# A change to a kernel

A Trainium2 kernel in raw Bass. Each change is traced through the code before it is run; then its result is given, and at the end why.

## The inputs

From the reference program:

~~~python
kernel_name = 'mk_audio_tower_d2_tok_audfeat512_r4_128af0'
~~~

The reference program's inputs, by name, type and shape:

~~~text
x: float32 [64, 125, 128]
L0_tok_Wl: float32 [124, 128]
L0_tok_bl: float32 [124]
L0_tok_bias: float32 [128]
L0_tok_Wc: float32 [512, 128, 31]
L0_tok_bc: float32 [512]
L0_tok_W2: float32 [128, 512]
L0_tok_b2: float32 [128]
L0_attn_wq: complex64 [8, 16, 16]
L0_attn_wk: complex64 [8, 16, 16]
L0_attn_wv: complex64 [8, 16, 16]
L0_attn_w1: complex64 [128, 128]
L0_attn_w2: complex64 [128, 128]
L0_attn_gn_scale: float32 [128]
L0_attn_gn_bias: float32 [128]
L0_ffn_Wg: float32 [128, 8]
L0_ffn_W1: float32 [8, 128, 512]
L0_ffn_b1: float32 [8, 512]
L0_ffn_W2: float32 [8, 512, 128]
L0_ffn_b2: float32 [8, 128]
L1_attn_Wq: float32 [128, 512]
L1_attn_Wkv: float32 [128, 1024]
L1_attn_Wo: float32 [512, 128]
L1_attn_mu: float32 [2, 8, 64]
L1_attn_gamma: float32 [128]
L1_attn_beta: float32 [128]
L1_ffn_gate_w: float32 [128, 16]
L1_ffn_gate_b: float32 [16]
L1_ffn_shared_w1: float32 [128, 192]
L1_ffn_shared_b1: float32 [192]
L1_ffn_shared_w2: float32 [96, 128]
L1_ffn_shared_b2: float32 [128]
L1_ffn_shared_act: float32 [5]
L1_ffn_expert_w1: float32 [16, 128, 192]
L1_ffn_expert_b1: float32 [16, 192]
L1_ffn_expert_w2: float32 [16, 96, 128]
L1_ffn_expert_b2: float32 [16, 128]
L1_ffn_expert_act: float32 [16, 5]
~~~

## The kernel

This version passes the check below. Parts that the changes do not touch are left out, as marked.

~~~python
import math
from contextlib import ExitStack
import numpy as np
import concourse.bass as bass
from concourse import mybir
F32 = mybir.dt.float32
F32R = mybir.dt.float32r
U32 = mybir.dt.uint32
ALU = mybir.AluOpType
ACT = mybir.ActivationFunctionType
AX = mybir.AxisListType
NB, T, C = 64, 125, 128
# ... lines 13 to 15 left out
NO = HID // 128
S = T - KT + 1
SP = S + 1
GB = 4
NG = NB // GB
N = GB * SP
WIDE = 512
RH, RD = 8, 16
E0, F0 = 8, 512
NF = F0 // 128
AH, AD = 8, 64
NHP = AH * AD // 128
E1, FI = 16, 96
BLK = 128
MAXB, PERE = 2 * NB * SP // BLK + E1 - 1, NB * SP // BLK
NSLOT = BLK * (E1 * PERE + MAXB + 1)
ROW = C + 2
LN_EPS = 1e-5
SELU_SCALE, SELU_ALPHA = 1.0507009873554805, 1.6732632423543772
MASKED = -3.0e38
NFQ = (T - 1) // 2
NF2 = 2 * NFQ + 1
def clear(nc, signals):
    with nc.Block() as block:
        @block.gpsimd
        def _(pool):
            clear_runs(pool, signals)
def clear_runs(pool, signals):
    numbers = sorted(signal.num for signal in signals)
    starts = [n for n in numbers if n - 1 not in numbers]
    ends = [n + 1 for n in numbers if n + 1 not in numbers]
    for first, end in zip(starts, ends):
        pool.sem_clear(range(first, end))
def phase_token_mixer(nc, sems, w, hT, ident):
    signals = []
    with ExitStack() as ctx:
        def sb(name, shape, dt=F32):
            return ctx.enter_context(nc.sbuf_tensor("a_" + name, shape, dt))
        def pb(name):
            return ctx.enter_context(nc.psum_tensor("a_" + name, [128, 512], F32))
        def sem(name):
            signals.append(sems.enter_context(nc.semaphore("a_" + name)))
            return signals[-1]
        QD = GB * HK
        PITCH = 128
        BS = 3
        WS = 3
        MPC = 8
        MPO = 128 // 4
        BANKS = [(0, 7)] + [(7 + 8 * i, min(15 + 8 * i, NF2)) for i in range(15)]
        NBK = len(BANKS)
        AHEAD = 4
        ZW, ZR = 8, 8
        EARLY, HELD = (6, 4, 4), 4
        V = sb("V", [128, NF2, 128])
        R = sb("R", [128, NFQ, 3 * NB])
        R0 = sb("R0", [128, NB])
        raw = [sb(f"raw{s}", [128, MPC, 128]) for s in range(WS)]
        dft_t = sb("dft_t", [T, NF2])
        dft_k = sb("dft_k", [128, NF2])
        idft = sb("idft", [NF2, SP])
        wl = sb("wl", [128, HK * KT])
        w2 = sb("w2", [128, NO, 128])
        vec = sb("vec", [128, NO + 2])
        bias_dc = sb("bias_dc", [128, 1])
        ln_alpha = sb("ln_alpha", [128, 1])
        mask = sb("mask", [T, HK * KT])
        blm = sb("blm", [T, HK * KT])
        tap_max = sb("tap_max", [T, QD])
        tap_sum = sb("tap_sum", [T, QD])
        tap_inv = sb("tap_inv", [T, QD])
        work = sb("work", [128, 13760])
        at = [0]
        def carve(rows, *shape):
            size = math.prod(shape)
            piece = work[0:rows, at[0]:at[0] + size]
            at[0] += size
            if len(shape) == 2:
                return piece.rearrange("p (a b) -> p a b", a=shape[0])
            return piece
        band = [carve(128, QD, PITCH) for s in range(BS)]
        wgt = [carve(128, QD, PITCH) for s in range(2)]
        prob = carve(T, QD, KT)
        x_tok = [carve(128, GB, C) for s in range(2)]
        x_T = [carve(C, GB, T) for s in range(2)]
# ... lines 101 to 107 stand in the diff
        z = [carve(128, GB * SP) for s in range(2)]
        p_log = pb("p_log")
        p_A = [pb("p_A0"), pb("p_A1")]
        p_V = [pb(f"p_V{r}") for r in range(4)]
        p_y = pb("p_y")
        p_out = p_log
        s_first, s_dft, s_late = sem("const_first"), sem("const_dft"), sem("const_late")
        s_xt, s_xtok = [sem("xT_in0"), sem("xT_in1")], [sem("xtok_in0"), sem("xtok_in1")]
        s_raw = [sem(f"raw_in{s}") for s in range(WS)]
        s_zero, s_blm, s_vec = sem("zeroed"), sem("blm"), sem("bias_dc")
        s_log, s_logc, s_max, s_shift, s_prob, s_sum, s_inv, s_wgt = (
            sem("logits"), sem("logits_copied"), sem("tap_max"), sem("shifted"), sem("prob"), sem("tap_sum"),
            sem("tap_inv"), sem("weights"))
        s_bw, s_br = [sem(f"band_written{s}") for s in range(BS)], [sem(f"band_read{s}") for s in range(BS)]
# ... lines 122 to 134 stand in the diff
            return scratch[s * 128 * row:(s + 1) * 128 * row].rearrange("(t a) -> t a", a=row)
        def skewed(s):
            first = s * 128 * row + HALF
            return scratch[first:first + 128 * (row - 1)].rearrange("(t a) -> t a", a=row - 1)
        def flat(ap):
            return ap.rearrange("t q k -> t (q k)")
        BIAS, B2 = NO, NO + 1
        PER, NSET = 4, NO * MPO // 4
        CHUNK = MPO // PER
        def beside_bank(o, i):
            if o == 0 or i % 2 == 0 or EARLY[o - 1] + i // 2 >= NG - HELD:
                return None
            return NG * (o - 1) + EARLY[o - 1] + i // 2
        def beside_weights(o, late):
            k = NG * o + late - (CHUNK - EARLY[o])
            return k if k >= 0 else None
        def landed(k):
            constant = k // NBK + 1 if k % ZW == 0 else 0
            return 16 * (k // ZW + 1 + constant)
        def copied(v):
            late = max(v - CHUNK, 0)
            return 2 * late, 4 * min(v, CHUNK) + 2 * late
        def vecs(j):
            return vec[:, j:j + 1]
        block = ctx.enter_context(nc.Block())
        @block.sync
        def _(sp):
            def load_xT(g):
                if g >= 2:
                    sp.wait_ge(s_log, g - 1)
                sp.dma_start(x_T[g % 2], w["xT"][:, g * GB:(g + 1) * GB, :]).then_inc(s_xt[g % 2], 16)
            def load_xtok(g):
                if g >= 2:
                    sp.wait_ge(s_ymm, GB * (g - 1))
                sp.dma_start(x_tok[g % 2], w["x_tok"][:, g * GB:(g + 1) * GB, :]).then_inc(s_xtok[g % 2], 16)
            def load_raw(i):
                if i >= WS:
                    sp.wait_ge(s_vmm, MPC // PER * (i - WS + 1))
                sp.dma_start(raw[i % WS][:, :, :], w["Wc"][:, i * MPC:(i + 1) * MPC, :]).then_inc(s_raw[i % WS], 16)
            def write_band(g):
                sp.wait_ge(s_wgt, g + 1)
                if g >= BS:
                    sp.wait_ge(s_br[g % BS], 16 * (g // BS))
                sp.dma_start(written(g % BS), flat(wgt[g % 2])).then_inc(s_bw[g % BS], 16)
            def read_band(g):
                sp.wait_ge(s_bw[g % BS], 16 * (g // BS + 1))
                if g >= BS:
                    sp.wait_ge(s_gmm, GB * (g - BS + 1))
                sp.dma_start(flat(band[g % BS])[:, 0:row - 1], skewed(g % BS)).then_inc(s_br[g % BS], 16)
            load_xT(0)
            for dst, src in ((wl[:, :], w["Wl"]), (mask[:, :], w["mask"]), (blm[:, :], w["bl"].partition_broadcast(T))):
                sp.dma_start(dst, src).then_inc(s_first, 16)
            load_xT(1)
            for dst, src in ((dft_t[:, :], w["dft_t"]), (dft_k[:, :], w["dft_k"])):
                sp.dma_start(dst, src).then_inc(s_dft, 16)
            load_raw(0)
            load_xtok(0)
            for dst, src in ((vec[:, :], w["vec"]), (ident[:, :], w["ident"]), (idft[:, :], w["idft"]),
                             (w2[:, :, :], w["W2"])):
                sp.dma_start(dst, src).then_inc(s_late, 16)
            load_xtok(1)
            load_raw(1)
            load_xT(2)
            load_xT(3)
            for g in range(NG):
                if 2 <= g - 2:
                    load_xtok(g - 2)
                write_band(g)
                if g >= 1:
                    read_band(g - 1)
                if g == 2:
                    load_raw(2)
                if 2 <= g and g + 2 < NG:
                    load_xT(g + 2)
                if g == 10:
                    load_raw(3)
            load_xtok(NG - 2)
            read_band(NG - 1)
            load_xtok(NG - 1)
            def write_z(o, i):
                k = NBK * o + i
                first, end = BANKS[i]
                z_out = zs[k % ZW]
                sp.wait_ge(s_zs[i % 2], NBK // 2 * o + i // 2 + 1)
                if i == 0:
                    sp.dma_start(spectra[o % 2][0, :, :], z_out[0:NB, 0, :]).then_inc(s_zw[k % ZW], 16)
                    first, z_out = 1, z_out[:, 1:4, :]
                sp.dma_start(spectra[o % 2][first:end, :, :].rearrange("(f r) b o -> (r b) f o", r=2),
                             z_out[:, 0:(end - first) // 2, :]).then_inc(s_zw[k % ZW], 16)
            def read_z(k):
                o, g = divmod(k, NG)
                if g == 0:
                    for s in range(ZW):
                        sp.wait_ge(s_zw[s], landed(NBK * (o + 1) - ZW + s))
# ... lines 229 to 234 stand in the diff
                for i in range(NBK):
                    write_z(o, i)
                    k = beside_bank(o, i)
                    if k is not None and k + ZR < NG * o:
                        read_z(k + ZR)
                for g in range(ZR if o == 0 else ZR - HELD):
                    read_z(NG * o + g)
                if o < NO - 1:
                    for late in range(CHUNK):
                        if late % 2 == 1 and 4 * o + 7 + late // 2 < NO * MPO // MPC:
                            load_raw(4 * o + 7 + late // 2)
                        if beside_weights(o, late) is not None:
                            read_z(beside_weights(o, late) + ZR)
            for k in range(NG * (NO - 1) + ZR - HELD, NG * NO):
                read_z(k)
        FIRST, DFT, LATE = 16 * 3, 16 * 2, 16 * 4
        @block.gpsimd
        def _(pool):
            nc.gpsimd.memset(flat(wgt[0]), 0.0).then_inc(s_zero, 1)
            nc.gpsimd.memset(flat(wgt[1]), 0.0).then_inc(s_zero, 1)
            nc.gpsimd.memset(ln_alpha[:, :], math.log(SELU_ALPHA)).then_inc(s_zero, 1)
        @block.tensor
        def _(pe):
            def logits(g):
                pe.wait_ge(s_xt[g % 2], 16 * (g // 2 + 1))
                if g >= 1:
                    pe.wait_ge(s_logc, g)
                for n in range(GB):
                    last = nc.tensor.matmul(p_log[0:T, n * HK * KT:(n + 1) * HK * KT], x_T[g % 2][:, n, :], wl[:, :],
                                            start=True, stop=True, skip_group_check=True)
                last.then_inc(s_log, 1)
            def copied_weights(v):
                on_act, on_dve = copied(v)
                if on_act:
                    pe.wait_ge(s_V[0], on_act)
                if on_dve:
                    pe.wait_ge(s_V[1], on_dve)
            def weights(v):
                i = v * PER // MPC
                pe.wait_ge(s_raw[i % WS], 16 * (i // WS + 1))
                copied_weights(v)
                for m in range(PER):
                    for r in range(4):
                        rows = slice(32 * r, 32 * r + KT)
                        last = nc.tensor.matmul(p_V[r][:, m * NF2:(m + 1) * NF2], raw[i % WS][rows, (v * PER + m) % MPC, :],
                                                dft_k[rows, :], start=True, stop=True, skip_group_check=True)
                last.then_inc(s_vmm, 1)
            def spread(g, n):
                b = GB * g + n
                if n == 0:
                    pe.wait_ge(s_br[g % BS], 16 * (g // BS + 1))
                if b >= 2:
                    pe.wait_ge(s_gt, b - 1)
                for h in range(HK):
                    last = nc.tensor.matmul(p_A[b % 2][0:T, h * NF2:(h + 1) * NF2], band[g % BS][0:T, n * HK + h, 0:T],
                                            dft_t[:, :], start=True, stop=True, skip_group_check=True)
                last.then_inc(s_gmm, 1)
            def taps(g, n):
                b = GB * g + n
                pe.wait_ge(s_gt, b + 1)
                if n == 0:
                    pe.wait_ge(s_xtok[g % 2], 16 * (g // 2 + 1))
                    if g >= 1:
                        pe.wait_ge(s_R, g)
                for h in range(HK):
                    last = nc.tensor.matmul(p_y[32 * h:32 * h + 32, n * NF2:(n + 1) * NF2],
                                            x_tok[g % 2][0:T, n, 32 * h:32 * h + 32], gt[b % 2][:, h, :],
                                            start=True, stop=True, skip_group_check=True)
                last.then_inc(s_ymm, 1)
            def product(o, i):
                first, end = BANKS[i]
                if i == 0:
                    copied_weights(CHUNK * (o + 1))
                    pe.wait_ge(s_R, NG)
                if o > 0 or i >= 2:
                    pe.wait_ge(s_zs[i % 2], NBK // 2 * o + i // 2)
                bank = p_A[i % 2]
                j, at = first, 0
                if j == 0:
                    nc.tensor.matmul(bank[0:NB, 0:128], R0[:, :], V[:, 0, :], start=True, stop=True, skip_group_check=True)
                    j, at = 1, 128
                while j < end:
                    f, cols = j // 2, slice(at, at + 128)
                    nc.tensor.matmul(bank[:, cols], R[:, f, 0:2 * NB], V[:, j, :], start=True, stop=False,
                                     skip_group_check=True)
                    last = nc.tensor.matmul(bank[:, cols], R[:, f, NB:3 * NB], V[:, j + 1, :], start=False, stop=True,
                                            skip_group_check=True)
                    j, at = j + 2, at + 128
                last.then_inc(s_zmm, 1)
            def to_time(k):
                pe.wait_ge(s_zr[k % ZR], 16 * (k // ZR + 1))
                if k >= NG * (NO - 1):
                    pe.wait_ge(s_zs[k % 2], NBK // 2 * NO)
                    pe.wait_ge(s_zc, k - 1)
# ... lines 329 to 335 stand in the diff
                pe.wait_ge(s_z, k + 1)
                if k >= 1:
                    pe.wait_ge(s_h, k)
                nc.tensor.matmul(p_out[:, 0:N], w2[:, k // NG, :], z[k % 2], start=True, stop=True).then_inc(s_omm, 1)
            def group(k):
                to_time(k)
                if k >= 2:
                    project(k - 2)
            pe.wait_ge(s_first, FIRST)
            for g in range(AHEAD):
                logits(g)
            pe.wait_ge(s_dft, DFT)
            for g in range(NG):
                spread(g, 0)
                if g > 0:
                    taps(g - 1, 3)
                if g % 2 == 0:
                    weights(g // 2)
                spread(g, 1)
                taps(g, 0)
                if g + AHEAD < NG:
                    logits(g + AHEAD)
                spread(g, 2)
                taps(g, 1)
                spread(g, 3)
                taps(g, 2)
            taps(NG - 1, 3)
            pe.wait_ge(s_late, LATE)
            for o in range(NO):
                for i in range(NBK):
                    product(o, i)
                    if beside_bank(o, i) is not None:
                        group(beside_bank(o, i))
                if o < NO - 1:
                    for v in range(CHUNK):
                        weights(CHUNK * (o + 1) + v)
                        if beside_weights(o, v) is not None:
                            group(beside_weights(o, v))
            for k in range(NG * (NO - 1) - HELD, NG * NO):
                group(k)
            project(NG * NO - 2)
            project(NG * NO - 1)
        @block.scalar
        def _(act):
            def g_out(g, n):
                b = GB * g + n
                act.wait_ge(s_gmm, b + 1)
                if b >= 2:
                    act.wait_ge(s_ymm, b - 1)
                nc.scalar.copy(gt[b % 2], p_A[b % 2][0:T, 0:HK * NF2].rearrange("t (h f) -> t h f", h=HK)).then_inc(s_gt, 1)
            def exps(g):
                act.wait_ge(s_shift, g + 1)
                nc.scalar.activation(prob, prob, ACT.Exp).then_inc(s_prob, 1)
            def spectrum_out(g):
                act.wait_ge(s_ymm, GB * (g + 1))
                if g == 0:
                    act.wait_ge(s_vec, 1)
                y = p_y[:, 0:GB * NF2].rearrange("c (n j) -> c n j", n=GB)
                parts = y[:, :, 1:NF2].rearrange("c n (f r) -> c f n r", r=2)
                at = slice(g * GB, (g + 1) * GB)
                nc.scalar.activation(R0[:, at], y[:, :, 0], ACT.Identity, bias=bias_dc[:, :])
                nc.scalar.copy(R[:, :, g * GB:(g + 1) * GB], parts[:, :, :, 0])
                nc.scalar.copy(R[:, :, NB + g * GB:NB + (g + 1) * GB], parts[:, :, :, 1])
                nc.scalar.mul(R[:, :, 2 * NB + g * GB:2 * NB + (g + 1) * GB], parts[:, :, :, 0], -1.0).then_inc(s_R, 1)
            def weights_out(v, r):
                act.wait_ge(s_vmm, v + 1)
                if v % CHUNK == 0 and r == 0:
                    act.wait_ge(s_zmm, NBK * (v // CHUNK))
                at = 32 * r + v % CHUNK * PER
                nc.scalar.copy(V[:, :, at:at + PER],
                               p_V[r][:, 0:PER * NF2].rearrange("c (o j) -> c j o", o=PER)).then_inc(s_V[0], 1)
            def z_out(o, i):
                first, end = BANKS[i]
                k = NBK * o + i
                act.wait_ge(s_zmm, k + 1)
                if k >= ZW:
                    act.wait_ge(s_zw[k % ZW], landed(k - ZW))
                z_out, bank = zs[k % ZW], p_A[0][:, :].rearrange("p (f o) -> p f o", o=128)
                pairs = slice(0, (end - first) // 2)
                if i == 0:
                    nc.scalar.copy(z_out[0:NB, 0, :], bank[0:NB, 0, :])
                    pairs = slice(1, 4)
                nc.scalar.copy(z_out[:, pairs, :], bank[:, pairs, :]).then_inc(s_zs[0], 1)
            def exp_z(k):
# ... lines 420 to 423 left out
                nc.scalar.activation(zc[g % 2], conv(k)[:, 0:N].rearrange("o (n s) -> o n s", n=GB), ACT.Identity,
# ... lines 425 to 458 left out
        def _(dve):
# ... lines 460 to 486 left out
            def weights_out(v, r):
# ... lines 488 to 492 left out
                nc.vector.tensor_copy(v_out, p_V[r][:, 0:PER * NF2].rearrange("c (o j) -> c j o", o=PER)).then_inc(s_V[1], 1)
# ... lines 494 to 560 left out
        def sem(n):
            signals.append(sems.enter_context(nc.semaphore(f"{name}_{n}")))
            return signals[-1]
# ... lines 564 to 620 left out
def phase_retention_and_first_mixture(nc, own_sems, sems, used, w, hT, ident, slots):
    own, signals = [], []
    with ExitStack() as ctx:
# ... lines 624 to 627 left out
        def sem(name):
            own.append(own_sems.enter_context(nc.semaphore("b_" + name)))
            return own[-1]
# ... lines 631 to 635 left out
        ROWS, FG = 128, NB * SP // WIDE
# ... lines 637 to 717 left out
        lists = nc.dram_tensor("c_share_lists", (2, 2 * WIDE), F32, kind="Internal").ap()
# ... lines 719 to 1294 left out
class Routing:
    N, ROWS, NG, PG, HALVES, RX = WIDE, 128, NB * SP // WIDE, WIDE // NB, 128 // NB, 4
# ... lines 1297 to 1300 left out
        def sem(name):
            signals.append(sems.enter_context(nc.semaphore("r_" + name)))
            return signals[-1]
# ... lines 1304 to 1307 left out
        self.before = sb("before", [128, 128])
# ... lines 1309 to 1378 left out
    def as_tokens(self, ap):
        return ap.rearrange("p (n k b) -> p n k b", n=GB, b=NB)
# ... lines 1381 to 1546 left out
def phase_attention(nc, block, sems, used, w, hT, ident, r):
    signals = []
    with ExitStack() as ctx:
# ... lines 1550 to 1553 left out
        def sem(name):
            signals.append(sems.enter_context(nc.semaphore("d_" + name)))
            return signals[-1]
        PB = 4
        NSTEP = SP // PB
        M = PB * NB
# ... lines 1560 to 2054 left out
def phase_second_mixture(nc, block, sems, w, ident, out, slots, s_sent, s_back, r):
    N, ROWS, NG = WIDE, 128, NB * SP // WIDE
    PG = WIDE // NB
    HALVES = ROWS // NB
    signals = []
    with ExitStack() as ctx:
# ... lines 2061 to 2064 left out
        def sem(name):
            signals.append(sems.enter_context(nc.semaphore("e_" + name)))
            return signals[-1]
# ... lines 2068 to 2120 left out
        again = nc.dram_tensor("e_again", (2 * NB * SP, 128), F32, kind="Internal").ap()
        weights = nc.dram_tensor("e_weights", (E1, 128, WROW), F32, kind="Internal").ap()
# ... lines 2123 to 2125 left out
        def store(eng, g):
            eng.wait_ge(s_fin, g + 1)
            for k in range(HALVES):
                first = g * PG + k * GB
                many = min(GB, S - first)
                eng.dma_start(out[:, first:first + many, :], acc[k * NB:(k + 1) * NB, g, 0:many, :]).then_inc(s_out, 16)
# ... lines 2132 to 2335 left out
        def _(pool):
            def send_back(k):
                pool.wait_ge(s_by, k + 1)
                nc.gpsimd.indirect_dma_start(
                    out=again, out_offset=bass.IndirectOffsetOnAxis(ap=xb[k % RL][:, 129:130].bitcast(U32), axis=0),
                    in_=by[k % RY][:, :], in_offset=None, bounds_check=2 * NB * SP - 1, oob_is_err=False)\
# ... lines 2342 to 2440 left out
            v.tensor_reduce(need[0][:, E1:2 * E1], more[:, :, :], AX.X, ALU.add).then_inc(s_tab, 1)
            for i, d in enumerate((1, 2, 4, 8)):
                dve.wait_ge(s_tab, 3 + i)
                src, dst = need[i % 2], need[1 - i % 2]
                v.tensor_tensor(dst[:, E1:2 * E1], src[:, E1:2 * E1], src[:, E1 - d:2 * E1 - d], ALU.add).then_inc(s_tab, 1)
            dve.wait_ge(s_tab, 7)
            ends = need[0][:, E1:2 * E1]
            v.tensor_scalar(passed[:, :], ends, number[:, 0:1], None, ALU.is_le).then_inc(s_more, 1)
            dve.wait_ge(s_more, 1)
            v.tensor_reduce(which[:, :], passed[:, :], AX.X, ALU.add)
            v.tensor_tensor(held[:, :], passed[:, :], ends, ALU.mult).then_inc(s_more, 1)
            dve.wait_ge(s_more, 2)
            v.tensor_reduce(starts[:, :], held[:, :], AX.X, ALU.max)
            v.scalar_tensor_tensor(place[:, 1:2], which[:, :], float(PERE), number[:, 0:1], ALU.mult, ALU.add)
            v.tensor_scalar(place[:, 0:1], which[:, :], float(E1 - 1), None, ALU.min).then_inc(s_more, 1)
            dve.wait_ge(s_more, 3)
            v.tensor_tensor(place[:, 1:2], place[:, 1:2], starts[:, :], ALU.subtract).then_inc(s_more, 1)
            shared_act(1)
            dve.wait_ge(s_more, 5)
            v.tensor_copy(table[:, 0:MAXB], p_l[0:2, 0:MAXB]).then_inc(s_tab, 2)
            for g in range(2, EARLY):
                shared_clip(g)
                shared_act(g)
            def block_clip(k):
                i, bank = k % RL, q_gu[k % 2]
                def limit(j):
                    return wb[i][0:FI, PR + j:PR + j + 1]
                dve.wait_ge(s_bm, 2 * k + 2)
                if k >= RB:
                    dve.wait_ge(s_bs, k - RB + 1)
                v.tensor_scalar(bgate[k % RB][:, :], bank[0:FI, 0:BLK], limit(HIG), limit(LOG), ALU.min, ALU.max).then_inc(s_bg, 1)
                v.tensor_scalar(bup[k % RB][:, :], bank[0:FI, BLK:2 * BLK], limit(HIU), limit(LOU), ALU.min, ALU.max).then_inc(s_bu, 1)
            def block_act(k):
                i = k % RL
                dve.wait_ge(s_bs, k + 1)
                dve.wait_ge(s_bu, k + 1)
                if k >= RA:
                    dve.wait_ge(s_bd, k - RA + 1)
                v.scalar_tensor_tensor(bact[k % RA][0:FI, :], bup[k % RB][:, :], wb[i][0:FI, PR + LIFT:PR + LIFT + 1],
                                       bswish[k % RB][:, :], ALU.add, ALU.mult).then_inc(s_ba, 1)
            for k in range(MAXB + 2):
                if 1 <= k <= MAXB:
                    block_clip(k - 1)
                if 2 <= k <= MAXB + 1:
                    block_act(k - 2)
                g = EARLY + k // PACE
                if g < NG:
                    if k % PACE == 6:
                        clip_gate(g, p_s)
                    if k % PACE == 11:
                        clip_lift(g, p_s)
                    if k % PACE == 13:
                        shared_act(g)
            dve.wait_ge(s_acc, NG)
            for g in range(NG):
                dve.wait_ge(s_yb[g % RF], 16 * (g // RF + 1))
                v.tensor_tensor(acc[:, g, :, :], acc[:, g, :, :], yb[g % RF][:, :, 0, :], ALU.add).then_inc(s_sum, 1)
                dve.wait_ge(s_sum, g + 1)
                v.tensor_tensor(acc[:, g, :, :], acc[:, g, :, :], yb[g % RF][:, :, 1, :], ALU.add).then_inc(s_fin, 1)
    return signals
def layouts(x):
    f = lambda a: np.ascontiguousarray(np.asarray(a))
    d = {}
    X = f(x["x"])
    d["xT"] = f(X.transpose(2, 0, 1))
    tokens = np.zeros((128, NB, C), np.float32)
    tokens[0:T] = X.transpose(1, 0, 2)
    d["x_tok"] = f(tokens)
    d["Wl"] = f(x["L0_tok_Wl"].T)
    d["W2"] = f(np.asarray(x["L0_tok_W2"]).T.reshape(NO, 128, C).transpose(1, 0, 2))
    taps = np.asarray(x["L0_tok_Wc"]).reshape(NO, 4, 32, C, KT).transpose(1, 4, 0, 2, 3)
    padded = np.zeros((4, 32, NO, 32, C), np.float32)
    padded[:, 0:KT] = taps
    d["Wc"] = f(padded.reshape(128, HID // 4, C))
    turns = 2.0 * np.pi * np.arange(T)[:, None] * np.arange(1, NFQ + 1)[None, :] / T
    waves = np.ones((T, NF2))
    waves[:, 1::2], waves[:, 2::2] = np.cos(turns), np.sin(turns)
    d["dft_t"] = f(waves.astype(np.float32))
    four = np.zeros((4, 32, NF2))
    four[:, 0:KT] = waves[0:KT]
# ... lines 2521 to 2526 stand in the diff
    d["ident"] = np.eye(128, dtype=np.float32)
    pos = np.arange(T)[:, None] + np.arange(KT)[None, :] - HALF
    complex_w = {n: np.asarray(x["L0_attn_" + n]) for n in ("wq", "wk", "wv", "w1", "w2")}
    parts = {n: (a.real, a.imag) for n, a in complex_w.items()}
    def blocks(a):
        out = np.zeros((128, 128), np.float32)
        for h in range(RH):
            out[h * RD:(h + 1) * RD, h * RD:(h + 1) * RD] = a[h]
        return out
    side = np.arange(128) // RD % 2
    d["half"] = f(np.stack([side == 0, side == 1], 1).astype(np.float32))
    d["wqk"] = f(np.stack([blocks(p.transpose(0, 2, 1)) for n in ("wq", "wk") for p in parts[n]], 1))
    d["wv"] = f(np.stack([blocks(p) for p in parts["wv"]], 1))
    d["w1"], d["rw2"] = f(parts["w1"][0]), f(parts["w2"][0])
    d["gn"] = f(np.stack([x["L0_attn_gn_scale"], x["L0_attn_gn_bias"]], 1))
    gammas = (1.0 - np.exp(np.linspace(np.log(1.0 / 512.0), np.log(1.0 / 32.0), RH))).astype(np.float32)
    ahead = np.arange(SP)[None, :] - np.arange(SP)[:, None]
    kept = np.where(ahead >= 0, gammas[:, None, None] ** np.maximum(ahead, 0).astype(np.float32), 0.0)
    kept = kept.astype(np.float32).reshape(RH // 2, 2, 1, SP, SP)
    d["decay"] = f(np.broadcast_to(kept, (RH // 2, 2, 2, SP, SP)).reshape(RH // 2, 4, SP, SP).transpose(2, 0, 1, 3))
    d["fWg"] = f(x["L0_ffn_Wg"])
    d["fW1"] = f(np.asarray(x["L0_ffn_W1"]).transpose(1, 0, 2).reshape(C, E0 * NF, 128))
    d["fW2"] = f(np.asarray(x["L0_ffn_W2"]).reshape(E0 * NF, 128, C).transpose(1, 0, 2))
    d["fb1"] = f(np.asarray(x["L0_ffn_b1"]).reshape(E0 * NF, 128).T)
    d["fb2"] = f(np.asarray(x["L0_ffn_b2"]).T)
    d["aWq"] = f(np.asarray(x["L1_attn_Wq"]).reshape(C, NHP, 128))
    d["aWk"] = f(np.asarray(x["L1_attn_Wkv"])[:, :AH * AD].reshape(C, NHP, 128))
    d["aWv"] = f(np.asarray(x["L1_attn_Wkv"])[:, AH * AD:])
    d["aWo"] = f(np.asarray(x["L1_attn_Wo"]).reshape(NHP, 128, C).transpose(1, 0, 2))
    d["amu"] = f(np.asarray(x["L1_attn_mu"]).reshape(2, NHP, 128).transpose(2, 0, 1))
    d["agb"] = f(np.stack([x["L1_attn_gamma"], x["L1_attn_beta"]], 1))
    head = np.arange(128) // 64
    d["neg_half"] = np.where(head[:, None] == head[None, :], -0.5, 0.0).astype(np.float32)
    d["q_rows"] = f(np.broadcast_to(np.repeat([-0.5, -1.5], 64).astype(np.float32), (128, 128)))
    stacked = {n: np.concatenate([x["L1_ffn_expert_" + n], np.asarray(x["L1_ffn_shared_" + n])[None]])
               for n in ("b1", "act")}
    d["eWg"], d["egb"] = f(x["L1_ffn_gate_w"]), f(x["L1_ffn_gate_b"])
    d["eW1"] = f(np.asarray(x["L1_ffn_expert_w1"]).reshape(E1, C, FI, 2).transpose(1, 0, 3, 2).reshape(C, E1, 2 * FI))
    d["eW2"] = f(np.asarray(x["L1_ffn_expert_w2"]).transpose(1, 0, 2))
    d["eb2"] = f(np.asarray(x["L1_ffn_expert_b2"])[None])
    d["eS1"] = f(np.asarray(x["L1_ffn_shared_w1"]).reshape(C, FI, 2).transpose(0, 2, 1).reshape(C, 2 * FI))
    d["eS2"] = f(np.concatenate([x["L1_ffn_shared_w2"], np.asarray(x["L1_ffn_shared_b2"])[None]]))
    d["epar"] = f(np.broadcast_to(stacked["act"].T[None], (FI, 5, E1 + 1)))
    d["eb1"] = f(stacked["b1"].reshape(E1 + 1, FI, 2).transpose(1, 2, 0))
    d["ebefore"] = np.triu(np.ones((128, 128), np.float32), 1)
    place = np.arange(2 * NB * SP).reshape(NB * SP // WIDE, 128, GB, 2)
    d["eids"] = f(place.astype(np.uint32).transpose(1, 3, 0, 2).reshape(128, 2, -1))
    d["efirst"] = f(np.broadcast_to(np.arange(E1, dtype=np.float32) * NB * SP, (128, E1)))
    steps = np.broadcast_to(float(BLK) * np.arange(PERE), (MAXB, PERE))
    d["enumber"] = f(np.concatenate([np.arange(MAXB)[:, None], steps], 1).astype(np.float32))
    d["mask"] = f(np.tile(np.where((pos >= 0) & (pos < T), 0.0, MASKED).astype(np.float32), (1, HK)))
    return d
def build(nc, w, out):
    with ExitStack() as ctx:
        hT = ctx.enter_context(nc.sbuf_tensor("hT", [C, NB, SP], F32))
        ident = ctx.enter_context(nc.sbuf_tensor("identity", [128, 128], F32))
        s_sent = [ctx.enter_context(nc.semaphore(f"sent{i}")) for i in range(4)]
        s_back = [ctx.enter_context(nc.semaphore(f"sent_back{i}")) for i in range(10)]
        slots = nc.dram_tensor("slots", (NSLOT, ROW), F32, kind="Internal").ap()
        sems = [ExitStack() for phase in range(5)]
        used = phase_token_mixer(nc, sems[0], w, hT, ident)
        used = phase_retention_and_first_mixture(nc, sems[4], sems[1], used, w, hT, ident, slots)
        sems[0].close()
        sems[4].close()
        routed = []
        r = Routing(nc, ctx, sems[3], routed, hT, ident, slots, s_sent)
        with nc.Block() as block:
            used = phase_attention(nc, block, sems[2], used, w, hT, ident, r)
            sems[1].close()
            late = phase_second_mixture(nc, block, sems[3], w, ident, out, slots, s_sent, s_back, r)
        clear(nc, [*used, *late, *routed, *s_sent, *s_back])
        sems[2].close()
        sems[3].close()
def kernel(**inputs):
    import concourse.bacc as bacc
    from concourse.bass_utils import run_bass_kernel_spmd
    arrays = layouts(inputs)
    nc = bacc.Bacc("TRN2", target_bir_lowering=False, num_devices=1)
    w = {name: nc.dram_tensor(f"in_{name}", a.shape, mybir.dt.from_np(a.dtype), kind="ExternalInput").ap()
         for name, a in arrays.items()}
    out = nc.dram_tensor("out_0", (NB, S, C), F32, kind="ExternalOutput").ap()
# ... lines 2608 to 2610 left out
~~~

## The check

Each version is built for the chip and then run in the instruction-level simulator with its race detector on. The run must end, and the outputs must be finite and agree with the reference within bounds. A version can fail by a data race, a semaphore race, a deadlock, NaN or inf, wrong values, a read of memory that it has not written, or a refusal by the build. The simulator fills memory that was never written with NaN and refuses most reads of bytes that still belong to an earlier tile.

## Change 1, to the kernel above

~~~diff
--- before.py
+++ after.py
@@ -101,7 +101,7 @@
         gt = [carve(T, HK, NF2) for s in range(2)]
         at[0] = 0
         zs = [carve(128, 4, 128) for s in range(ZW)]
-        zt = [carve(NF2, GB, 128) for s in range(ZR)]
+        zt = [carve(128, GB, 128) for s in range(ZR)]
         zc = [carve(128, GB, SP) for s in range(2)]
         ez = [carve(128, GB, SP) for s in range(2)]
         rz = [carve(128, GB, SP) for s in range(2)]
@@ -122,13 +122,14 @@
         s_gmm, s_gt, s_ymm, s_R = sem("g_product"), sem("g_copied"), sem("y_product"), sem("y_spectrum")
         s_vmm, s_V = sem("v_product"), [sem("v_copied_act"), sem("v_copied_dve")]
         s_zmm, s_zs = sem("z_product"), [sem("z_copied_act"), sem("z_copied_dve")]
+        s_pad = sem("table_padded")
         s_zw, s_zr = [sem(f"z_written{s}") for s in range(ZW)], [sem(f"z_read{s}") for s in range(ZR)]
         s_cmm, s_zc, s_ez, s_rz, s_z, s_omm, s_h = (
             sem("z_time"), sem("z_copied"), sem("z_exp"), sem("z_relu"), sem("z"), sem("out_product"),
             sem("h"))
         row = QD * PITCH
         scratch = nc.dram_tensor("band_scratch", (BS * 128 * row,), F32, kind="Internal").ap()
-        spectra = [nc.dram_tensor(f"z_scratch{s}", (NF2, NB, 128), F32, kind="Internal").ap() for s in range(2)]
+        spectra = [nc.dram_tensor(f"z_scratch{s}", (128, NB, 128), F32, kind="Internal").ap() for s in range(2)]
         def conv(k):
             return p_A[k % 2] if k >= NG * (NO - 1) else p_y
         def written(s):
@@ -229,6 +230,9 @@
                 if k >= ZR:
                     sp.wait_ge(s_cmm, k - ZR + 1)
                 sp.dma_start(zt[k % ZR], spectra[o % 2][:, g * GB:(g + 1) * GB, :]).then_inc(s_zr[k % ZR], 16)
+            for padded in spectra:
+                sp.dma_start(padded[NF2:128, :, :], w["none"]).then_inc(s_pad, 16)
+            sp.wait_ge(s_pad, 16 * 2)
             for i in range(4, 7):
                 load_raw(i)
             for o in range(NO):
@@ -329,7 +333,7 @@
                 elif k >= 1:
                     pe.wait_ge(s_zc, k)
                 for n in range(GB):
-                    last = nc.tensor.matmul(conv(k)[:, n * SP:(n + 1) * SP], zt[k % ZR][:, n, :], idft[:, :],
+                    last = nc.tensor.matmul(conv(k)[:, n * SP:(n + 1) * SP], zt[k % ZR][0:NF2, n, :], idft[:, :],
                                             start=True, stop=True, skip_group_check=True)
                 last.then_inc(s_cmm, 1)
             def project(k):
@@ -2521,6 +2525,7 @@
     d["dft_k"] = f(four.reshape(128, NF2).astype(np.float32))
     back = waves[0:SP].T * (2.0 / T)
     back[0] /= 2.0
+    d["none"] = np.zeros((128 - NF2, NB, 128), np.float32)
     d["idft"] = f(back.astype(np.float32))
     d["vec"] = f(np.stack([*np.asarray(x["L0_tok_bc"]).reshape(NO, 128), x["L0_tok_bias"], x["L0_tok_b2"]], 1))
     d["bl"] = f(x["L0_tok_bl"])
~~~

### Trace

1. Hunks in order.
 - `zt` carve: rows go from NF2 to 128; columns stay GB*128 per slot.
 - New semaphore `s_pad`; each `spectra` DRAM tensor goes from (NF2, NB, 128) to (128, NB, 128).
 - SP queue: two DMAs from `w["none"]` into `padded[NF2:128, :, :]`, then a wait for 32, ahead of `load_raw(4)`.
 - `to_time`: the stationary operand becomes `zt[k % ZR][0:NF2, n, :]`.
 - `layouts`: new array `none`, shape (128 - NF2, NB, 128).

2. Constants. T=125 gives NFQ=62 and NF2=125, so the pad is 3 rows. With HK=4 (`32 * h` fills 128 rows of `p_y`) and KT=31, the first carve is 3*2048 + 2*2048 + 496 + 2*512 + 2*500 + 2*500 = 13760, exactly the width of `work`. That gives S=95, SP=96, N=384.

3. Does the second carve still fit? `carve` advances by `math.prod(shape)`, which excludes rows. zs 4096, zt 4096, then zc, ez, rz, z at 768 each: 11264 of 13760, unchanged. SBUF does not grow. 128 rows is the height of `work`.

4. Rows 125..127 of `zt` are newly written. Whose bytes are they? Slots 0..3 lie at columns 4096..6143, which is `band[2]`; slots 4..7 lie at 6144..8191, which is `wgt[0]`.
 - `band[2]` is last written on all 128 rows by `read_band(14)`. `spread(14, 0)` waits for `s_br[2]` at 16*(14//3+1)=80, and PE reads only rows 0:T.
 - `wgt[0]` is last read on all rows by `write_band(14)`. SP waits for `s_bw[2]` at 80 in `read_band(14)`. Pool's memset of those rows precedes the reads by `write_band` through the DVE part, whose lines are left out; the old reads already cover those rows.

5. Is `read_z(0)` after the PE side of that? It waits for all eight `s_zw`; those come from `write_z`, which waits for `s_zs`, raised after `s_zmm`, from `product`, which PE issues after `spread(14, 0)`. The chain closes over rows 125..127 too.

6. Later reuse of a slot: `read_z(8)` writes slot 0 after `s_cmm` >= 1. `to_time(0)` waited for `s_zr[0]` >= 16 before its matmuls, so the first DMA had fully landed and been consumed. The last, k=NG*NO-1, follows the same formula.

7. Who writes DRAM rows 125..127 before `read_z` reads them? `for padded in spectra` covers both tensors, so o%2 = 0 and 1 are both filled. Source and destination are both (3, 64, 128), 98304 bytes. Could the shared `s_pad` pass early? The total is 2*16=32 and the wait is for 32, so both DMAs must give their full count; the Trainium skill's DMA page says only the full count means that all data landed. SP issues every `read_z` after this wait.

8. Do `write_z` ranges meet the pad? The last bank is (119, 125), six rows in three pairs, ending at row 124. Bank 0 writes row 0 and then 1..6. The ranges are disjoint, and the pad has landed before any of these is issued. Nothing rewrites the pad for o >= 2.

9. Reads: `spectra[o % 2][:, g * GB:(g + 1) * GB, :]` is (128, 4, 128), and `zt` is (128, 4, 128). The shapes match. By the same page the engine split goes from 5 for 125 rows to 16 for 128; the completion count stays 16 either way, so `16 * (k // ZR + 1)` still holds. The descriptor count is 128 runs of 2048 bytes over 16 engines, far below 65,535.

10. Matmul: stationary [125, 128] against `idft` [125, 96], both starting at partition 0. The contraction is the same as before, so the pad values never enter a sum. K was 125 already.

11. Can the new wait deadlock? The two DMAs depend on no other engine, and SP holds nothing that they need. `load_raw(4)` is only delayed; `weights(8)` and later ones wait for raw loads, while SP proceeds once the pad lands.

12. `s_pad` goes through `sem`, so it enters `signals` and the clearing of `used`; all its increments have arrived by the SP wait. Phase A goes from 60 semaphores to 61. Other phases' semaphores are open at the same time and their counts are left out, so the sum cannot be formed.

13. `w` is built from every entry of `arrays`, so `w["none"]` exists as float32. `NF2` and `NB` are module names; the key collides with no printed key.

14. Weighing: no fault was found. The riskiest access is the read of rows 125..127 of `spectra` into `zt`; `sp.wait_ge(s_pad, 16 * 2)` closes it in DRAM, and the `s_zw` chain closes it over the old `band[2]` and `wgt[0]` bytes. The remaining doubt is the unseen semaphore total. The forecast is a pass.

Verdict before the run: it passes the check (chance of passing: 91 in 100).

### Result

The version passed the check. It also gave the right result on a Trainium2 chip.

## Why change 1 passed

A near version produced NaN or inf:

~~~text
NonfiniteError: z_scratch0 has 1536 nan elements, 2.34375%
~~~

From that version to this one:

~~~diff
--- before.py
+++ after.py
@@ -123,4 +123,5 @@
         s_vmm, s_V = sem("v_product"), [sem("v_copied_act"), sem("v_copied_dve")]
         s_zmm, s_zs = sem("z_product"), [sem("z_copied_act"), sem("z_copied_dve")]
+        s_pad = sem("table_padded")
         s_zw, s_zr = [sem(f"z_written{s}") for s in range(ZW)], [sem(f"z_read{s}") for s in range(ZR)]
         s_cmm, s_zc, s_ez, s_rz, s_z, s_omm, s_h = (
@@ -230,4 +231,7 @@
                     sp.wait_ge(s_cmm, k - ZR + 1)
                 sp.dma_start(zt[k % ZR], spectra[o % 2][:, g * GB:(g + 1) * GB, :]).then_inc(s_zr[k % ZR], 16)
+            for padded in spectra:
+                sp.dma_start(padded[NF2:128, :, :], w["none"]).then_inc(s_pad, 16)
+            sp.wait_ge(s_pad, 16 * 2)
             for i in range(4, 7):
                 load_raw(i)
@@ -2522,4 +2526,5 @@
     back = waves[0:SP].T * (2.0 / T)
     back[0] /= 2.0
+    d["none"] = np.zeros((128 - NF2, NB, 128), np.float32)
     d["idft"] = f(back.astype(np.float32))
     d["vec"] = f(np.stack([*np.asarray(x["L0_tok_bc"]).reshape(NO, 128), x["L0_tok_bias"], x["L0_tok_b2"]], 1))
~~~

The change makes `read_z` move 128 rows of `spectra`, while `write_z` fills only rows 0 to 124: the last bank is rows 119 to 124. The easiest place to break is therefore rows 125 to 127 of each DRAM tensor. The loop `for padded in spectra` fills `padded[NF2:128, :, :]` from `w["none"]`. SP then holds at `sp.wait_ge(s_pad, 16 * 2)` before any `read_z`. Two DMAs of 16 meet that wait only when both are complete.

The near version lacks `s_pad`, those DMAs and the array. Its message counts 1536 NaN elements, 2.34375%. That is 3 rows x 4 batches x 128 columns out of 128 x 4 x 128 = 65536, the unwritten part of one `read_z` slice of `z_scratch0`. The deciding rule comes from the check: memory never written holds NaN, and the message shows that a DMA read of it is reported.

The NaN rows would not have entered the product, since `zt[k % ZR][0:NF2, n, :]` takes 125 rows. So the near failure likely does no harm on a chip (not run). In `zt`, the added rows cover old `band[2]` and `wgt[0]` bytes; the `s_zw` waits, with the `s_bw` and `s_br` waits before them, order those.

The trace in hindsight. The forecast was right. Step 7 decided it: both tensors are padded and 2*16=32 is awaited before `read_z`. Step 8 adds that no bank reaches row 125.

Recounted: carve totals 13760 and 11264, pad transfer 98304 bytes, `s_bw[2]` and `s_br[2]` at 80, 128 runs, engine split 5 to 16, semaphores 60 to 61.

Step 2 infers HK and KT from use, as their definitions are left out; the exact 13760 supports them. Step 4 leans on left-out DVE lines for the order after the memset of `wgt`. Step 12 left the semaphore total open; the successful build settles that doubt.

To carry over. When a DMA is widened to a full 128 rows, check that the added source rows are written, in every buffer of the rotation, and awaited before the first read, even if no later instruction uses them.
